# A change to a kernel

A Trainium2 kernel in raw Bass. Each change is traced through the code before it is run; then its result is given, and at the end why.

## The inputs

From the reference program:

~~~python
kernel_name = 'mk_macaron_d1_jaxref_r4_be4fd2'
~~~

The reference program's inputs, by name, type and shape:

~~~text
L0_attn_x: float32 [2, 4096, 256]
L0_attn_Wq: float32 [256, 256]
L0_attn_Wk: float32 [256, 256]
L0_attn_Wv: float32 [256, 256]
L0_attn_Wb: float32 [256, 4]
L0_attn_conv_q_w: float32 [256, 1, 4]
L0_attn_conv_k_w: float32 [256, 1, 4]
L0_attn_conv_v_w: float32 [256, 1, 4]
L0_attn_rms_w: float32 [64]
L0_attn_Wo: float32 [256, 256]
L0_ffn_gate_w: float32 [256, 8]
L0_ffn_w1: float32 [8, 256, 128]
L0_ffn_w2: float32 [8, 128, 256]
L0_ffn_w3: float32 [8, 256, 128]
~~~

## The kernel

This version passes the check below. Parts that the changes do not touch are left out, as marked.

~~~python
from contextlib import ExitStack
import concourse.bass as bass
from concourse import mybir
P = 128
B, L, DM = 2, 4096, 256
NT = B * L // P
KC = DM // P
E, HF = 8, 128
TPB = 4
TB = TPB * P
H, D, KW = 4, 64, 4
PR = H // 2
NB = NT // TPB
GB = 8
# ... lines 15 to 29 left out
def wait(eng, sem, value):
    if not (isinstance(value, int) and value <= 0):
        eng.wait_ge(sem, value)
# ... lines 33 to 66 left out
def ffn(nc, name, src, xrows, sums, others_of, kept, fresh, first_stage):
    ctx = ExitStack()
    with ctx:
# ... lines 70 to 80 left out
        before = sb("before", [P, P])
        ones = sb("ones", [P, P])
# ... lines 83 to 110 left out
        upto8 = sb("upto8", [P, 2, 2 * GB, E])
        choice = picked[:, :, GB:]
# ... lines 113 to 115 left out
        row = sb("row", [P, 2, GB, E])
# ... lines 117 to 149 left out
        both = pt("both", [P, 2, KC, TB])
# ... lines 151 to 174 left out
        PICK, ROWS = 11, 5
# ... lines 176 to 187 left out
        def table_row(k, which, engine, most):
            _, got = nc.values_load_multi_w_load_instructions(
                tab[0:1, which, TPB * k:TPB * (k + 1)], engines=[engine], min_val=0, max_val=most,
                skip_runtime_bounds_check_because="the table holds sums of at most seven ones, and rows of the lists")
# ... lines 192 to 245 left out
        def _(pe):
# ... lines 247 to 255 left out
            def logits(m, h):
# ... lines 257 to 259 left out
                for j in range(TPB):
                    c = (TPB * h + j) * E
                    for q in range(KC):
                        last = pe.matmul(lg[:, c:c + E], xT[:, h, q, j * P:(j + 1) * P], gws[:, q, :],
                                         start=(h == 0 and j == 0 and q == 0), stop=(q == KC - 1),
                                         skip_group_check=True)
                last.then_inc(lg_done, 1)
            def positions(m):
                pe.wait_ge(consts, CONSTS)
                pe.wait_ge(mask_ready, m + 1)
                wait(pe, row_part, ROWS * m)
                pe.matmul(pos[:, 0:2 * GB * E], before[:], choice.rearrange("p r j e -> p r (j e)"),
                          start=True, stop=False, skip_group_check=True)
                pe.matmul(pos[:, 0:2 * GB * E], ones[:],
                          upto8[:, :, GB - 1:2 * GB - 1].rearrange("p r j e -> p r (j e)"),
                          start=False, stop=True, skip_group_check=True)
                pe.matmul(pos[:, 2 * GB * E:2 * (GB + 1) * E], ones[:], upto8[:, :, 2 * GB - 1, :],
                          start=False, stop=True, skip_group_check=True).then_inc(pos_done, 1)
# ... lines 278 to 287 left out
            def up(k, experts):
# ... lines 289 to 292 left out
                for j in range(TPB):
                    for t, (a, b) in enumerate(TERMS):
                        for q in range(KC):
                            last = pe.matmul(hp[:, j, :], (xhi, xlo)[b][:, k % 2, q, j * P:(j + 1) * P],
                                             ws[:, bass.ds(experts[j], 1), a, q].rearrange("p o d -> p (o d)"),
                                             start=(j % 2 == 0 and t == 0 and q == 0), stop=(t == 2 and q == KC - 1),
                                             skip_group_check=True)
# ... lines 300 to 309 left out
            def down(k, experts):
# ... lines 311 to 313 left out
                for j in range(TPB):
                    for t, (a, b) in enumerate(TERMS):
                        last = pe.matmul(yb[:, j, :], (hhi, hlo)[b][:, k % 2, j * P:(j + 1) * P],
                                         ws[:, bass.ds(experts[j], 1), a, 2].rearrange("p o d -> p (o d)"),
                                         start=(j % 2 == 0 and t == 0), stop=(t == 2), skip_group_check=True)
                last.then_inc(down_done, 1)
            if first_stage:
# ... lines 321 to 326 left out
                for m in range(NG):
# ... lines 328 to 330 left out
                    positions(m)
# ... lines 332 to 351 left out
        def _(dve):
# ... lines 353 to 372 left out
            def choose(m):
                n = PICK * m
# ... lines 375 to 386 left out
                dve.tensor_tensor(choice[:, 0], first[:], over(rank1[:]), ALU.is_equal).then_inc(pick, 1)
                dve.wait_ge(pick, n + 3)
                dve.scalar_tensor_tensor(others[:], choice[:, 0], -3.0e38, lsub[:, :, 0:E], ALU.mult, ALU.add)\
# ... lines 390 to 399 left out
                dve.tensor_tensor(choice[:, 1], ranked[:], over(rank2[:]), ALU.is_equal).then_inc(pick, 1)
                dve.wait_ge(pick, n + 9)
                dve.tensor_tensor(upto2[:, :, GB:], choice, picked[:, :, GB - 1:2 * GB - 1], ALU.add).then_inc(pick, 1)
# ... lines 403 to 406 left out
                dve.tensor_tensor(upto8[:, :, GB:], upto4[:, :, GB:], upto4[:, :, GB - 4:2 * GB - 4], ALU.add)\
# ... lines 408 to 424 left out
            def places(m):
                n = ROWS * m
                dve.wait_ge(pos_done, m + 1)
                dve.tensor_tensor(row[:], pos[:, 0:2 * GB * E].rearrange("p (r j e) -> p r j e", r=2, e=E),
# ... lines 429 to 433 left out
                dve.tensor_tensor(chosen[:], choice, row[:], ALU.mult).then_inc(row_part, 1)
# ... lines 435 to 439 left out
            def tile_table():
                end = nextrow[:, NG % 2] if first_stage else kept.ends[:]
                if first_stage:
                    dve.wait_ge(row_part, ROWS * NG)
# ... lines 444 to 508 left out
            if first_stage:
# ... lines 510 to 512 left out
                for buf in (picked, upto2, upto4, upto8):
# ... lines 514 to 554 left out
        def _(act):
# ... lines 556 to 559 left out
            def exps(m):
                act.wait_ge(pick, PICK * m + 5)
# ... lines 562 to 568 left out
            def scaled(k):
# ... lines 570 to 574 left out
                for j in range(TPB):
                    row = xin[:, k % 5, j]
                    last = act.activation(xs[:, k % 2, j], row[:, 0:DM], ACT.Identity, scale=row[:, c:c + 1],
                                          bias=row[:, c + 1:c + 2])
# ... lines 579 to 632 left out
        def _(pool):
# ... lines 634 to 639 left out
            def scatter(m):
                pool.wait_ge(row_part, ROWS * (m + 1))
# ... lines 642 to 649 left out
            def put(k):
                pool.wait_ge(to_ready, k + 1)
                wait_results(pool, k + 1)
                adds = k >= NSP and others_of is None
# ... lines 654 to 662 left out
            if first_stage:
# ... lines 664 to 669 left out
                pool.memset(before[:], 1.0).then_inc(consts, 1)
                pool.wait_ge(consts, 1)
                pool.affine_select(out=before[:], in_=before[:], compare_op=ALU.is_ge, fill=0.0, base=-1,
                                   pattern=[[1, P]], channel_multiplier=-1).then_inc(consts, 1)
                pool.memset(ones[:], 1.0).then_inc(consts, 1)
# ... lines 675 to 699 left out
def attention(nc, name, src, others_of, mid_x, dst, xrows, n_dram, i_dram, r_dram, kept, fresh):
    ctx = ExitStack()
    NS = L // P
# ... lines 703 to 706 left out
    with ctx:
# ... lines 708 to 777 left out
        before = sb("before", [P, P])
        ones = sb("ones", [P, P])
# ... lines 780 to 802 left out
        upto8 = sb("upto8", [P, 2, 2 * GB, E])
        choice = picked[:, :, GB:]
        lsum = sb("lsum", [P, GB])
        scl = sb("scl", [P, 2, GB])
        row = sb("row", [P, 2, GB, E])
# ... lines 808 to 815 left out
        sc = pt("sc", [P, 2, 512])
# ... lines 817 to 844 left out
        (gT_done, gT_ready, glg_done, glg_read, gstats_part, gmv_ready, gvar_ready, grstd_ready, gnorm_part, gpick,
         gmask_ready, gexp_ready, gscl_part, gscl_ready, gpos_done, grow_part, grow_made, xg_loaded, gscattered) = (
            sem(n) for n in ("gT_done", "gT_ready", "glg_done", "glg_read", "gstats_part", "gmv_ready", "gvar_ready",
                             "grstd_ready", "gnorm_part", "gpick", "gmask_ready", "gexp_ready", "gscl_part",
                             "gscl_ready", "gpos_done", "grow_part", "grow_made", "xg_loaded", "gscattered"))
# ... lines 850 to 856 left out
        SOLVE = 2 * SB - 2
        R16 = 16 * 6
        ZEROED = 10
        NORM, PICK, ROWS = 4, 13, 5
        def after(f):
            m, par, turn = f
            return m + 1, (par + 1) % 4, turn + par % 2
        def steps_of(eng, body):
            def go(i, c, f, g, t, s, u, v):
                body(*(((4 * i + c + d), (c + d) % 4, 2 * i + (c + d) // 2) if on else None
                       for d, on in ((3, f), (2, g), (1, t), (0, s), (-1, u))),
                     ((i - 1 if c > 0 else i - 2), c) if v else None)
            for c in range(1, 4):
                go(-1, c, True, c > 1, c > 2, False, False, False)
            for i in range(2):
                for c in range(4):
                    go(i, c, True, True, True, True, i + c > 0, i > 0 and c > 0)
            with eng.Fori(2, NS // 4 - 1) as i:
                for c in range(4):
                    go(i, c, True, True, True, True, True, True)
# ... lines 877 to 883 stand in the diff
                wait(sp, sem, value)
                pass_by(sp, passed)
            def store_x(f):
                m, par, _ = f
                hold(x_ready, m + 1)
                sp.dma_start(mid_v[m], xin[:, par]).then_inc(x_stored, 16)
            def load_residual(st):
                m, par, _ = st
                hold(stored, 16 * (m - 1))
                hold(gT_done, m - 1)
                hold(gmv_ready, m - 1)
                hold(x_stored, 16 * (m + 1))
                sp.dma_start(xres[:, par % 2], mid_v[m]).then_inc(res_loaded, 16)
            def store_result(st):
                m, par, _ = st
                hold(y_read, m + 1)
                sp.dma_start(o_v[m], xres[:, par % 2]).then_inc(stored, 16)
            def load_batch(v):
                n = v[0]
                hold(stored, 64 * (n + 1))
# ... lines 904 to 936 left out
            def body(f, g, t, s, u, v):
                more = f and not (isinstance(f[0], int) and f[0] + 1 >= NS)
# ... lines 939 to 955 left out
            hold(stored, 16 * NS)
            hold(gscattered, 16 * 2 * NT)
        @block.tensor
        def _(pe):
# ... lines 960 to 968 left out
            def project(out, w, col, start):
                for k, (a, b) in enumerate(TERMS):
                    for q in range(KC):
                        last = pe.matmul(out, w[:, a, q, col], (xhi, xlo)[b][:, q, :], skip_group_check=True,
# ... lines 973 to 1013 left out
            def gram(g, q):
# ... lines 1015 to 1017 left out
                for s in range(2):
# ... lines 1019 to 1021 left out
                    for h in range(2):
                        last = pe.matmul(tp[:, s, h * 2 * P:(h + 1) * 2 * P], kx[:, q, s, h, :],
                                         kq[:, par, q, s], start=(h == 0), stop=True, skip_group_check=True)
                    last.then_inc(gram_done[s], 1)
            def first_products16(t):
                m, par, _ = t
                pe.wait_ge(r16_ready, R16 * (m + 1))
                for s in range(2):
                    pe.wait_ge(gram_read[s], min(PR * (m + 2), PR * NS) if isinstance(m, int) else PR * (m + 2))
                pe.wait_ge(n16_ready, m + 1)
                for i in range(4):
                    last = pe.matmul(tp[:, 0, i * P:(i + 1) * P], n16[:, i], r16b[:, i],
                                     start=(i == 0), stop=True, skip_group_check=True)
                last.then_inc(x16_done, 1)
            def second_products16(t):
                m, par, _ = t
                pe.wait_ge(x16_ready, m + 1)
                for i in range(4):
                    last = pe.matmul(tp[:, 1, 0:P], i16[:, i], x16[:, i], start=(i == 0), stop=(i == 3),
                                     skip_group_check=True)
                last.then_inc(u16_done, 1)
            def first_products32(t):
# ... lines 1044 to 1054 left out
                for s in range(2):
                    for j in range(2):
                        last = pe.matmul(tp[:, 0, (2 * s + j) * P:(2 * s + j + 1) * P],
                                         n32[:, s, j], r32b[:, j, s],
                                         start=(s == 0 and j == 0), stop=True, skip_group_check=True)
                last.then_inc(x32_done, 1)
            def second_products32(t):
# ... lines 1062 to 1064 left out
                for s in range(2):
                    for j in range(2):
                        last = pe.matmul(tp[:, 0, s * P:(s + 1) * P], i32[:, s, j], x32[:, s, j],
                                         start=(s == 0 and j == 0), stop=(j == 1), skip_group_check=True)
                last.then_inc(u32_done, 1)
            def first_products64(t):
# ... lines 1071 to 1074 left out
                for s in range(2):
                    for h in range(H):
                        pe.transpose(tp[0:64, s, h * 64:(h + 1) * 64], tu[0:64, s, h, 0:64], ident[0:64, 0:64])
                    for h in range(H):
                        last = pe.matmul(tp[0:64, s, 2 * P + h * 64:2 * P + (h + 1) * 64],
                                         nn[:, par % 2, s, h, 0:64], tu[:, s, h, P // 2:],
                                         start=(h == 0), stop=True, skip_group_check=True)
                    last.then_inc(tx_done[s], 1)
            def second_products64(t):
                m, par, _ = t
                for s in range(2):
                    pe.wait_ge(tx_ready[s], m + 1)
                    pass_by(pe, passed)
                    for h in range(H):
                        last = pe.matmul(tp[0:64, s, h * 64:(h + 1) * 64], tt[0:64, s, h], x64[0:64, s, h],
                                         start=(h == 0), stop=True, skip_group_check=True)
                    last.then_inc(u64_done[s], 1)
            def column_sums():
                pe.wait_ge(g_set, 3)
                pe.wait_ge(g_loaded, 16)
                for q in range(KC):
                    last = pe.matmul(sc[:, 1, 0:E], ones[:], gws[:, q, :], start=(q == 0), stop=(q == KC - 1),
                                     skip_group_check=True)
                last.then_inc(colsum_done, 1)
            def gate_turn(u):
                m, par, _ = u
                pe.wait_ge(y_read, m + 1)
                for s in range(2):
                    pe.wait_ge(s_ready[s], m + 3 if not isinstance(m, int) else min(m + 3, NS + 1))
                pass_by(pe, passed)
                for q in range(KC):
                    for s in range(2):
                        last = pe.transpose(sc[:, 0, (2 * q + s) * P:(2 * q + s + 1) * P],
                                            xres[:, par % 2, s, q * P:(q + 1) * P], ident[:])
                last.then_inc(gT_done, 1)
            def gate_products(u):
                m = u[0]
                pe.wait_ge(gT_ready, m + 1)
                wait(pe, glg_read, m)
                for s in range(2):
                    for q in range(KC):
# ... lines 1116 to 1129 stand in the diff
            def state_in(st, v):
# ... lines 1131 to 1141 stand in the diff
                    last.then_inc(ks_done[s], 1)
            def out_in(st):
                m, par, _ = st
                wait(pe, y_read, m)
                for s in range(2):
                    for r in range(PR):
                        pe.matmul(ob[:, s * DM + r * P:s * DM + (r + 1) * P], kq[:, par, r, s, 1, :],
                                  state[:, s, r, :], start=(s == 0 and r == 0), stop=False, skip_group_check=True)
            def mids(st):
                m, par, _ = st
                for s in range(2):
                    pe.wait_ge(r_ready[s], m + 1)
                    pe.wait_ge(tc_ready[s], m + 1)
                    for h in range(H):
                        r = h // 2
                        last = pe.matmul(sc[:, s, h * P:(h + 1) * P], tc[:, s, h, :], vn[:, par, s, r * P:(r + 1) * P],
                                         start=(h == 0), stop=True, skip_group_check=True)
                    last.then_inc(mid_done[s], 1)
            def state_out(st):
                m, par, _ = st
                for s in range(2):
                    pe.wait_ge(mid_ready[s], m + 1)
                    mm = mid[:, s].rearrange("p h (g d) -> p (h g) d", d=D)
                    for r in range(PR):
                        last = pe.matmul(sc[:, s, r * P:(r + 1) * P], ktok[:, par, s, r * P:(r + 1) * P],
                                         mm[:, 4 * r:4 * r + 4:3, :], start=(r == 0), stop=True,
                                         skip_group_check=True)
                    last.then_inc(ds_done[s], 1)
            def outputs(st):
                m, par, _ = st
                for s in range(2):
                    pe.wait_ge(mid_ready[s], m + 1)
                    for h in range(H):
                        r = h // 2
                        last = pe.matmul(ob[:, s * DM + r * P:s * DM + (r + 1) * P], at[:, par, s, h, :],
                                         mid[:, s, h, :], start=False, stop=(h % 2 == 1), skip_group_check=True)
# ... lines 1178 to 1186 left out
            def out_project(st):
# ... lines 1188 to 1190 left out
                for s in range(2):
                    for k, (a, b) in enumerate(TERMS):
                        for r in range(PR):
                            last = pe.matmul(ob[:, s * DM:(s + 1) * DM], (othi, otlo)[b][:, r, s, :], wos[:, a, r, :],
                                             start=(s == 0 and k == 0 and r == 0), stop=(k == 2 and r == PR - 1),
                                             skip_group_check=True)
                last.then_inc(y_done, 1)
            def body(f, g, t, s, u, v):
                if s:
                    state_in(s, v)
                if g:
                    if isinstance(g[0], int) and g[0] == 0:
# ... lines 1203 to 1217 left out
                    qkv(f, 0)
                    beta_rows(f)
                if t:
                    second_products16(t)
                if f:
                    qkv(f, 1)
                if t:
                    first_products32(t)
                if s:
                    out_turn(s)
                if f:
                    qkv(f, 2)
                if t:
                    second_products32(t)
                if f:
                    beta_turn(f)
                if s:
                    state_out(s)
                if t:
# ... lines 1237 to 1251 stand in the diff
        @block.vector
        def _(dve):
            def norm_stats(f):
                m, par, turn = f
                dve.wait_ge(x_ready, m + 1)
                wait(dve, xn_ready, m)
                for s in range(2):
                    dve.bn_stats(stats[:, s, :], xin[:, par, s, :]).then_inc(stats_part, 1)
                dve.wait_ge(stats_part, 2 * (m + 1))
                pass_by(dve, passed)
                for s in range(2):
                    last = dve.bn_aggr(mv[:, s, :], stats[:, s, :])
                last.then_inc(stats_ready, 1)
            def norm_in(f):
                m, par, turn = f
                dve.wait_ge(rstd_ready, m + 1)
                wait(dve, xT_done, m)
                for s in range(2):
                    last = dve.tensor_scalar(xn[:, s, :], xin[:, par, s, :], mv[:, s, 0:1], rstd[:, s:s + 1],
                                             ALU.subtract, ALU.mult)
                last.then_inc(xn_ready, 1)
            def x_low(f):
                m = f[0]
                dve.wait_ge(xhi_ready, m + 1)
                dve.tensor_tensor(xlo[:].rearrange("p c t -> p (c t)"), fr[:, 0, :],
                                  xhi[:].rearrange("p c t -> p (c t)").bitcast(F32), ALU.subtract).then_inc(xlo_ready, 1)
# ... lines 1278 to 1370 left out
            def remainder(st):
                m, par, _ = st
                for s in range(2):
                    dve.wait_ge(ks_done[s], m + 1)
                    dve.wait_ge(vn_ready, m + 1)
                    dve.tensor_tensor(vn[:, par, s, :], vn[:, par, s, :], sc[:, s, 0:DM], ALU.subtract)\
                       .then_inc(r_ready[s], 1)
            def state_add(st):
                m = st[0]
                for s in range(2):
                    dve.wait_ge(ds_done[s], m + 1)
                    d = sc[:, s, 0:DM].rearrange("p (r c) -> p r c", c=P)
# ... lines 1383 to 1401 left out
                m = st[0]
                dve.wait_ge(othi_ready, m + 1)
                dve.tensor_tensor(otlo[:].rearrange("p r s t -> p (r s t)"), ob[:],
                                  othi[:].rearrange("p r s t -> p (r s t)").bitcast(F32), ALU.subtract)\
                   .then_inc(otlo_ready, 1)
            def residual(st):
                m, par, _ = st
                dve.wait_ge(y_done, m + 1)
                dve.wait_ge(res_loaded, 16 * (m + 1))
                x = xres[:, par % 2].rearrange("p s d -> p (s d)")
                dve.tensor_tensor(x, ob[:], x, ALU.add).then_inc(y_read, 1)
            def gate_stats(u):
                m, par, _ = u
                dve.wait_ge(y_read, m + 1)
                pass_by(dve, passed)
                for s in range(2):
                    dve.bn_stats(gstats[:, s, :], xres[:, par % 2, s, :]).then_inc(gstats_part, 1)
                dve.wait_ge(gstats_part, 2 * (m + 1))
                pass_by(dve, passed)
# ... lines 1421 to 1429 stand in the diff
                return t.unsqueeze(2).broadcast_to([P, GB, E])
            def of_tiles(t):
                return t.unsqueeze(1).broadcast_to([P, GB, E])
            def gate_norm(v):
                n = v[0]
                if isinstance(n, int) and n == 0:
                    dve.wait_ge(g_set, 6)
                    dve.wait_ge(colsum_ready, 1)
                    dve.wait_ge(zeroed, 1 + ZEROED)
                dve.wait_ge(grstd_ready, n + 1)
                pass_by(dve, passed)
                dve.tensor_tensor(gshift[:].rearrange("p (c s) -> p c s", s=2), gmv[:, :, :, 0],
                                  grstd[:].rearrange("p (c s) -> p c s", s=2), ALU.mult).then_inc(gnorm_part, 1)
                dve.wait_ge(glg_read, 4 * (n + 1))
                dve.tensor_tensor(gscaled[:], glg[:], over(grstd[:]), ALU.mult).then_inc(gnorm_part, 1)
                dve.wait_ge(gnorm_part, NORM * n + 1)
# ... lines 1446 to 1452 stand in the diff
                dve.tensor_reduce(lmax[:], gnormed[:], AX.X, ALU.max).then_inc(gpick, 1)
                dve.wait_ge(gpick, k + 1)
                wait(dve, gexp_ready, n)
                dve.tensor_tensor(lsub[:, :, 0:E], gnormed[:], over(lmax[:]), ALU.subtract).then_inc(gpick, 1)
                dve.wait_ge(gpick, k + 2)
                dve.scalar_tensor_tensor(first[:], lsub[:, :, 0:E], 0.0, of_tiles(rank[:]), ALU.is_ge, ALU.mult)\
                   .then_inc(gpick, 1)
                dve.wait_ge(gpick, k + 3)
                dve.tensor_reduce(rank1[:], first[:], AX.X, ALU.max).then_inc(gpick, 1)
# ... lines 1462 to 1467 stand in the diff
                dve.wait_ge(gpick, k + 6)
                dve.tensor_reduce(lsub[:, :, E], others[:], AX.X, ALU.max).then_inc(gpick, 1)
                dve.wait_ge(gpick, k + 7)
                dve.tensor_tensor(second[:], others[:], over(lsub[:, :, E]), ALU.is_equal).then_inc(gpick, 1)
                dve.wait_ge(gpick, k + 8)
                dve.tensor_tensor(ranked[:], second[:], of_tiles(rank[:]), ALU.mult).then_inc(gpick, 1)
                dve.wait_ge(gpick, k + 9)
# ... lines 1475 to 1480 stand in the diff
                dve.tensor_tensor(upto4[:, :, GB:], upto2[:, :, GB:], upto2[:, :, GB - 2:2 * GB - 2], ALU.add)\
                   .then_inc(gpick, 1)
                dve.wait_ge(gpick, k + 13)
                dve.tensor_tensor(upto8[:, :, GB:], upto4[:, :, GB:], upto4[:, :, GB - 4:2 * GB - 4], ALU.add)\
                   .then_inc(gmask_ready, 1)
            def gate_scores(v):
                n = v[0]
                dve.wait_ge(gexp_ready, n + 1)
                dve.tensor_reduce(lsum[:], lexp[:, :, 0:E], AX.X, ALU.add).then_inc(gscl_part, 1)
                dve.wait_ge(gscl_part, 2 * n + 1)
                dve.reciprocal(scl[:, 0], lsum[:]).then_inc(gscl_part, 1)
                dve.wait_ge(gscl_part, 2 * n + 2)
                dve.tensor_tensor(scl[:, 1], lexp[:, :, E], scl[:, 0], ALU.mult).then_inc(gscl_ready, 1)
            def gate_row_ends(v):
                n = v[0]
                factors, addends = (xg[:, :, DM + 1 + k:DM + 5:2] for k in range(2))
                scores = scl[:].rearrange("p r j -> p j r")
                wait(dve, gscattered, 16 * 2 * GB * n)
                pass_by(dve, passed)
                dve.tensor_scalar(xg[:, :, DM], xg[:, :, DM], 4.0 * P, None, ALU.add).then_inc(grow_made, 1)
                dve.wait_ge(gscl_ready, n + 1)
                dve.tensor_tensor(factors, scores, grstd[:].unsqueeze(2).broadcast_to([P, GB, 2]), ALU.mult)\
                   .then_inc(grow_made, 1)
                dve.scalar_tensor_tensor(addends, scores, -1.0, gshift[:].unsqueeze(2).broadcast_to([P, GB, 2]),
# ... lines 1505 to 1514 stand in the diff
                   .then_inc(grow_part, 1)
                dve.wait_ge(grow_part, ROWS * n + 2)
                dve.tensor_tensor(chosen[:], choice, row[:], ALU.mult).then_inc(grow_part, 1)
                dve.wait_ge(grow_part, ROWS * n + 3)
                dve.tensor_reduce(slot[:], chosen[:], AX.X, ALU.add).then_inc(grow_part, 1)
                dve.wait_ge(grow_part, ROWS * n + 4)
                wait(dve, gscattered, 16 * 2 * GB * n)
                dve.tensor_copy(slots[:], slot[:]).then_inc(grow_part, 1)
            def column_sums_out():
                dve.wait_ge(colsum_done, 1)
                dve.tensor_copy(colsum[:], sc[:, 1, 0:E]).then_inc(colsum_ready, 1)
            def clear_buffers():
                for s in range(2):
                    dve.memset(state[:, s], 0.0).then_inc(s_ready[s], 1)
                for buf in (mid, r16b, i16, i32, tu, r32b):
                    dve.memset(buf[:], 0.0).then_inc(zeroed, 1)
                for buf in (picked, upto2, upto4, upto8):
                    dve.memset(buf[:, :, 0:GB], 0.0).then_inc(zeroed, 1)
            def add_experts(f):
                m, par, turn = f
                dve.wait_ge(x_loaded[par % 2], 32 * (turn + 1))
                wait(dve, x_ready, m)
                pass_by(dve, passed)
                dve.tensor_tensor(xin[:, par], xin[:, par], yin[:, par % 2], ALU.add).then_inc(x_ready, 1)
            add_experts((0, 0, 0))
            norm_stats((0, 0, 0))
            norm_in((0, 0, 0))
            dve.memset(raw[:], 0.0).then_inc(zeroed, 1)
            dve.wait_ge(zeroed, 1)
            def body(f, g, t, s, u, v):
                more = f and not (isinstance(f[0], int) and f[0] + 1 >= NS)
                if g:
                    if isinstance(g[0], int) and g[0] == 0:
                        dve.wait_ge(masks, 1)
                    gram_out(g, 0)
                if f:
                    history(f)
                if s:
# ... lines 1553 to 1565 stand in the diff
                    add_experts(after(f))
                if t:
                    first_out16(t)
                if more:
                    norm_stats(after(f))
                if t:
                    second_out16(t)
                if s:
                    out_scale(s)
                if f:
                    conv(f, 0, 1)
                    conv(f, 0, 2, 3)
                if t:
                    first_out32(t)
                if f:
                    conv(f, 1, 1, 2)
                if t:
                    second_out32(t)
                if s:
                    out_low(s)
                if f:
                    conv(f, 1, 3)
                if s:
                    state_add(s)
                if f:
                    if isinstance(f[0], int) and f[0] == 0:
                        clear_buffers()
                    betas(f)
                    conv(f, 2, 1, 2)
                    conv(f, 2, 3)
                if s:
# ... lines 1597 to 1612 stand in the diff
            steps_of(dve, body)
        @block.scalar
        def _(act):
            def load_x(f):
                m, par, _ = f
                wait(act, x_stored, 16 * (m - 3))
                wait(act, x_ready, m - 1)
                pass_by(act, passed)
                act.dma_start(xin[:, par], x_v[m]).then_inc(x_loaded[par % 2], 16)
                act.dma_start(yin[:, par % 2], y_v[m]).then_inc(x_loaded[par % 2], 16)
            def x_high(f):
                m = f[0]
                act.wait_ge(xT_done, m + 1)
                wait(act, qkv_done, 3 * m)
                act.activation(xhi[:].rearrange("p c t -> p (c t)"), fr[:, 0, :], ACT.Copy).then_inc(xhi_ready, 1)
            def raw_out(f, j):
                m = f[0]
                act.wait_ge(qkv_done, 3 * m + j + 1)
                act.wait_ge(hist_ready, m + 1)
                act.activation(raw[:, j].rearrange("p r s t -> p (r s) t")[:, :, KW - 1:],
# ... lines 1633 to 1714 left out
            def mid_out(st):
                m = st[0]
                for s in range(2):
                    act.wait_ge(mid_done[s], m + 1)
                    mm = mid[:, s].rearrange("p h (g d) -> p (h g) d", d=D).rearrange("p (r g) d -> p r g d", r=PR)
                    pp = sc[:, s, :].rearrange("p (r g d) -> p r g d", r=PR, d=D)
# ... lines 1721 to 1731 left out
            def gate_turned(u):
                m = u[0]
                act.wait_ge(gT_done, m + 1)
                wait(act, glg_done, m)
                act.activation(gT[:].rearrange("p c t -> p (c t)"), sc[:, 0, :], ACT.Copy).then_inc(gT_ready, 1)
            def gate_exps(v):
                n = v[0]
                act.wait_ge(gpick, PICK * n + 7)
# ... lines 1740 to 1742 left out
            def body(f, g, t, s, u, v):
                more = f and not (isinstance(f[0], int) and f[0] + 1 >= NS)
# ... lines 1745 to 1756 left out
                    first_rows(t)
                if f:
                    beta_tanh(f)
                    tap0(f, 0)
                if t:
                    rows32(t)
                if f:
                    raw_out(f, 1)
                if t:
                    inverses32(t)
                if f:
                    tap0(f, 1)
                    raw_out(f, 2)
                    tap0(f, 2)
                if s:
                    out_high(s)
                if t:
                    first_out64(t)
                if f:
# ... lines 1776 to 1787 stand in the diff
            count = [0]
            def link(ins):
                count[0] += 1
                ins.then_inc(mask_step, 1)
                pool.wait_ge(mask_step, count[0])
            def select(view, pattern, base, mult, op=ALU.is_ge, fill=0.0):
                link(pool.affine_select(out=view, in_=view, compare_op=op, fill=fill, base=base, pattern=pattern,
                                        channel_multiplier=mult))
            def inverse_std(m):
                pool.wait_ge(stats_ready, m + 1)
                wait(pool, xn_ready, m)
                pass_by(pool, passed)
                pool.tensor_scalar(var_eps[:], mv[:, :, 1], EPS, None, ALU.add).then_inc(rstd_part, 1)
                pool.wait_ge(rstd_part, m + 1)
                pool.tensor_tensor(rstd[:], var_eps[:], powers[:, 1, 0:2], ALU.pow).then_inc(rstd_ready, 1)
            def gate_pow(v):
                n = v[0]
                pool.wait_ge(gmv_ready, 4 * (n + 1))
                wait(pool, grow_made, 3 * n)
# ... lines 1807 to 1811 left out
            def gate_scatter(v, rows):
                n = v[0]
                pool.wait_ge(grow_part, ROWS * (n + 1))
                pool.wait_ge(grow_made, 3 * (n + 1))
                pool.wait_ge(xg_loaded, 32 * (n + 1))
                pass_by(pool, passed)
                for k in rows:
                    r, j = k // GB, k % GB
                    pool.indirect_dma_start(
                        out=xrows, out_offset=bass.IndirectOffsetOnAxis(ap=slots[:, r, j:j + 1], axis=0),
                        in_=xg[:, j, :], in_offset=None).then_inc(gscattered, 16)
# ... lines 1823 to 1844 left out
            pool.memset(ones[:], 1.0).then_inc(g_set, 1)
            pool.memset(before[:], 1.0).then_inc(g_set, 1)
            pool.wait_ge(g_set, 2)
            pool.affine_select(out=before[:], in_=before[:], compare_op=ALU.is_ge, fill=0.0, base=-1,
# ... lines 1849 to 1896 left out
                pool.tensor_scalar(ovar[:], oms[:], 1.0 / D, None, ALU.mult).then_inc(ovar_part, 1)
                pool.tensor_scalar(oeps[:], ss[:, par, :, 1, :], D * EPS, None, ALU.mult).then_inc(ovar_part, 1)
                pool.wait_ge(ovar_part, 2 * m + 2)
                pool.tensor_tensor(osum[:], ovar[:], oeps[:], ALU.add).then_inc(osum_ready, 1)
                pool.wait_ge(osum_ready, m + 1)
                wait(pool, on_ready, m)
                pool.tensor_tensor(og[:], osum[:], powers[:, 1, :].rearrange("p (s h) -> p s h", s=2),
                                   ALU.pow).then_inc(og_ready, 1)
            def body(f, g, t, s, u, v):
                more = f and not (isinstance(f[0], int) and f[0] + 1 >= NS)
                if v and v[1] == 1:
                    gate_pow(v)
                if s:
                    out_factor(s)
                if more:
                    inverse_std(f[0] + 1)
                if g:
                    invert_blocks(g, 1, SB // 2 - 2)
                    invert_blocks(g, SB // 2 - 2, SB - 1)
                if f:
# ... lines 1917 to 1925 stand in the diff
        return nc.dram_tensor(n, shape, F32, kind="Internal").ap()
    first_sums, second_results = dram("first_sums", [B * L, DM]), dram("second_results", [B * L, DM])
    x1, x2 = dram("x_after_first", [B * L, DM]), dram("x_after_attention", [B * L, DM])
    xrows = dram("rows_in", [NROWS, ROW])
    n_dram, i_dram = dram("small_blocks", [8, 8, 16, 16]), dram("small_inverses", [8, 8, 16, 16])
    r_dram = dram("small_inverses_turned", [16, 8, 8, 16])
    fresh = Fresh(wq, wk, wv, wb, cq, ck, cv, rms_w, wo, gate_w, w1, w2, w3)
    flat_x, flat_out = x.rearrange("b l d -> (b l) d"), out.rearrange("b l d -> (b l) d")
    with ExitStack() as ctx:
        kept = Kept(ctx, nc)
        ffn(nc, "ffn1", flat_x, xrows, first_sums, second_results, kept, fresh, True)
        kept.clear_semaphores()
        attention(nc, "attn", first_sums, second_results, x1, x2, xrows, n_dram, i_dram, r_dram, kept, fresh)
        kept.clear_semaphores()
        ffn(nc, "ffn2", x2, xrows, flat_out, None, kept, fresh, False)
_INS = ["L0_attn_x", "L0_attn_Wq", "L0_attn_Wk", "L0_attn_Wv", "L0_attn_Wb", "L0_attn_conv_q_w", "L0_attn_conv_k_w",
        "L0_attn_conv_v_w", "L0_attn_rms_w", "L0_attn_Wo", "L0_ffn_gate_w", "L0_ffn_w1", "L0_ffn_w2", "L0_ffn_w3"]
_OUTS = [((B, L, DM), "float32")]
def kernel(**inputs):
# ... lines 1945 to 1960 left out
~~~

## The check

Each version is built for the chip and then run in the instruction-level simulator with its race detector on. The run must end, and the outputs must be finite and agree with the reference within bounds. A version can fail by a data race, a semaphore race, a deadlock, NaN or inf, wrong values, a read of memory that it has not written, or a refusal by the build. The simulator fills memory that was never written with NaN and refuses most reads of bytes that still belong to an earlier tile.

## Change 1, to the kernel above

~~~diff
--- before.py
+++ after.py
@@ -877,7 +877,8 @@
             for c in range(4):
                 go(NS // 4 - 1, c, c < 1, c < 2, c < 3, True, True, True)
             go(NS // 4, 0, False, False, False, False, True, True)
-            go(NS // 4, 1, False, False, False, False, False, True)
+            for c in range(1, 3):
+                go(NS // 4, c, False, False, False, False, False, True)
         @block.sync
         def _(sp):
             def hold(sem, value):
@@ -1116,14 +1117,13 @@
                         last = pe.matmul(sc[:, 1, s * E:(s + 1) * E], gT[:, q, s * P:(s + 1) * P], gws[:, q, :],
                                          start=(s == 0 and q == 0), stop=(q == KC - 1), skip_group_check=True)
                 last.then_inc(glg_done, 1)
-            def positions(v):
+            def positions(v, u):
                 n = v[0]
                 pe.wait_ge(gmask_ready, n + 1)
-                wait(pe, glg_read, 4 * (n + 1) + 1 if not isinstance(n, int) else min(4 * (n + 1) + 1, NS))
-                a, b = 2 * GB * E, 2 * (GB + 1) * E
-                pe.matmul(sc[:, 1, 0:a], before[:], choice.rearrange("p r j e -> p r (j e)"),
-                          start=True, stop=False, skip_group_check=True)
-                pe.matmul(sc[:, 1, 0:a], ones[:], upto8[:, :, GB - 1:2 * GB - 1].rearrange("p r j e -> p r (j e)"),
+                a, b = 2 * E + 2 * GB * E, 2 * E + 2 * (GB + 1) * E
+                pe.matmul(sc[:, 1, 2 * E:a], before[:], choice.rearrange("p r j e -> p r (j e)"),
+                          start=u is None, stop=False, skip_group_check=True)
+                pe.matmul(sc[:, 1, 2 * E:a], ones[:], upto8[:, :, GB - 1:2 * GB - 1].rearrange("p r j e -> p r (j e)"),
                           start=False, stop=True, skip_group_check=True)
                 pe.matmul(sc[:, 1, a:b], ones[:], upto8[:, :, 2 * GB - 1, :],
                           start=False, stop=True, skip_group_check=True).then_inc(gpos_done, 1)
@@ -1131,11 +1131,12 @@
                 m, par, _ = st
                 if isinstance(m, int) and m == 0:
                     pe.wait_ge(colsum_ready, 1)
-                wait(pe, glg_read, m - 1)
-                if v and v[1] == 2:
-                    pe.wait_ge(grow_part, ROWS * v[0] + 2)
                 for s in range(2):
                     pe.wait_ge(s_ready[s], m + 1)
+                    if s == 1:
+                        wait(pe, glg_read, m - 1)
+                        if v and v[1] == 3:
+                            pe.wait_ge(grow_part, ROWS * v[0] + 2)
                     for r in range(PR):
                         last = pe.matmul(sc[:, s, r * P:(r + 1) * P], kq[:, par, r, s, 0, :], state[:, s, r, :],
                                          start=(r == 0), stop=True, skip_group_check=True)
@@ -1237,15 +1238,16 @@
                     first_products64(t)
                 if s:
                     out_project(s)
+                if u:
+                    gate_turn(u)
                 if f:
                     turn_back(f)
                 if t:
                     second_products64(t)
                 if u:
-                    gate_turn(u)
                     gate_products(u)
-                if v and v[1] == 1:
-                    positions(v)
+                if v and v[1] == 2:
+                    positions(v, u)
                 if t and isinstance(t[0], int) and t[0] == 0:
                     column_sums()
             steps_of(pe, body)
@@ -1421,9 +1423,11 @@
                 for s in range(2):
                     last = dve.bn_aggr(gmv[:, par, s, :], gstats[:, s, :])
                 last.then_inc(gmv_ready, 1)
-            def gate_products_out(u):
+            def gate_products_out(u, v):
                 m, par, _ = u
                 dve.wait_ge(glg_done, m + 1)
+                if v and v[1] == 2:
+                    dve.wait_ge(gpos_done, v[0] + 1)
                 dve.tensor_copy(glg[:, 2 * par:2 * par + 2].rearrange("p j e -> p (j e)"), sc[:, 1, 0:2 * E])\
                    .then_inc(glg_read, 1)
             def over(t):
@@ -1446,7 +1450,7 @@
                 dve.tensor_tensor(gcorr[:], over(gshift[:]), of_tiles(colsum[:]), ALU.mult).then_inc(gnorm_part, 1)
                 dve.wait_ge(gnorm_part, NORM * n + 3)
                 dve.tensor_tensor(gnormed[:], gscaled[:], gcorr[:], ALU.subtract).then_inc(gnorm_part, 1)
-            def gate_choose(v):
+            def gate_first(v):
                 n = v[0]
                 k = PICK * n
                 dve.wait_ge(gnorm_part, NORM * (n + 1))
@@ -1462,6 +1466,9 @@
                 dve.wait_ge(gpick, k + 4)
                 wait(dve, gpos_done, n)
                 dve.tensor_tensor(choice[:, 0], first[:], over(rank1[:]), ALU.is_equal).then_inc(gpick, 1)
+            def gate_second(v):
+                n = v[0]
+                k = PICK * n
                 dve.wait_ge(gpick, k + 5)
                 dve.scalar_tensor_tensor(others[:], choice[:, 0], -3.0e38, lsub[:, :, 0:E], ALU.mult, ALU.add)\
                    .then_inc(gpick, 1)
@@ -1475,6 +1482,9 @@
                 dve.tensor_reduce(rank2[:], ranked[:], AX.X, ALU.max).then_inc(gpick, 1)
                 dve.wait_ge(gpick, k + 10)
                 dve.tensor_tensor(choice[:, 1], ranked[:], over(rank2[:]), ALU.is_equal).then_inc(gpick, 1)
+            def gate_sums(v):
+                n = v[0]
+                k = PICK * n
                 dve.wait_ge(gpick, k + 11)
                 dve.tensor_tensor(upto2[:, :, GB:], choice, picked[:, :, GB - 1:2 * GB - 1], ALU.add).then_inc(gpick, 1)
                 dve.wait_ge(gpick, k + 12)
@@ -1505,10 +1515,10 @@
                                          ALU.mult, ALU.mult).then_inc(grow_made, 1)
             def gate_places(v):
                 n = v[0]
-                a, b = 2 * GB * E, 2 * (GB + 1) * E
+                a, b = 2 * E + 2 * GB * E, 2 * E + 2 * (GB + 1) * E
                 dve.wait_ge(gpos_done, n + 1)
                 wait(dve, grow_part, ROWS * n)
-                dve.tensor_tensor(row[:], sc[:, 1, 0:a].rearrange("p (r j e) -> p r j e", r=2, e=E),
+                dve.tensor_tensor(row[:], sc[:, 1, 2 * E:a].rearrange("p (r j e) -> p r j e", r=2, e=E),
                                   kept.ends[:].unsqueeze(2).broadcast_to([P, 2, GB, E]), ALU.add).then_inc(grow_part, 1)
                 dve.wait_ge(grow_part, ROWS * n + 1)
                 dve.tensor_tensor(kept.ends[:], kept.ends[:], sc[:, 1, a:b].rearrange("p (r e) -> p r e", r=2), ALU.add)\
@@ -1553,13 +1563,15 @@
                     remainder(s)
                 if g:
                     gram_out(g, 1)
+                if f:
+                    x_low(f)
                 if v and v[1] == 1:
                     gate_norm(v)
-                    gate_choose(v)
+                    gate_first(v)
+                if v and v[1] == 2:
+                    gate_sums(v)
                 if u:
                     gate_stats(u)
-                if f:
-                    x_low(f)
                 if s:
                     out_norm(s)
                 if more:
@@ -1597,16 +1609,20 @@
                     residual(s)
                 if t:
                     scale_inverse(t)
+                if v and v[1] == 1:
+                    gate_second(v)
+                if t:
                     second_out64(t)
                 if more:
                     norm_in(after(f))
+                if v and v[1] == 2:
+                    gate_scores(v)
+                    gate_row_ends(v)
                 if f:
                     norms(f)
                 if u:
-                    gate_products_out(u)
-                if v and v[1] == 1:
-                    gate_scores(v)
-                    gate_row_ends(v)
+                    gate_products_out(u, v)
+                if v and v[1] == 2:
                     gate_places(v)
                 if t and isinstance(t[0], int) and t[0] == 0:
                     column_sums_out()
@@ -1776,12 +1792,13 @@
                     silus(f, 0)
                     silus(f, 1)
                     silus(f, 2)
+                if u:
+                    gate_turned(u)
+                if f:
                     lone_keys(f)
                     squares(f)
                 if v and v[1] == 1:
                     gate_exps(v)
-                if u:
-                    gate_turned(u)
             steps_of(act, body)
         @block.gpsimd
         def _(pool):
@@ -1917,9 +1934,8 @@
                     key_norms(f)
                     values(f)
                 if v and v[1] != 1:
-                    gate_scatter(v, {2: range(6), 3: range(6, 11), 0: range(11, 16)}[v[1]])
-                elif v and isinstance(v[0], int) and v[0] == NS // 4 - 1:
-                    gate_scatter(v, range(16))
+                    last = isinstance(v[0], int) and v[0] == NS // 4 - 1
+                    gate_scatter(v, range(16) if last else {2: range(4), 3: range(4, 10), 0: range(10, 16)}[v[1]])
             steps_of(pool, body)
 def build(nc, x, wq, wk, wv, wb, cq, ck, cv, rms_w, wo, gate_w, w1, w2, w3, out):
     def dram(n, shape):
~~~

### Trace

**Step 1. The diff in order.**
- `steps_of`: the tail gains `go(8, 2, ...)`. NS = 32, so NS // 4 = 8.
- PE `positions(v, u)`: columns in `sc[:, 1]` shift from 0:144 to 16:160, `start=u is None`, and the `glg_read` wait goes.
- PE `state_in`: the `glg_read` and `grow_part` waits move to s == 1, and the batch condition becomes v[1] == 3.
- PE body: `gate_turn` moves before `turn_back`, and `positions` moves to v[1] == 2.
- DVE `gate_products_out(u, v)`: gains a `gpos_done` wait.
- DVE `gate_choose` becomes `gate_first`, `gate_second` and `gate_sums`.
- DVE `gate_places`: reads the shifted columns.
- DVE body: `x_low` moves up and the gate parts are spread over steps 1 and 2.
- ACT body: `gate_turned` moves before `lone_keys`.
- Pool body: scatters become 4, 6 and 6, or all 16 for the last batch.

**Step 2. Which batches run.** At (i, c), u is 4i+c-1. v is (i-1, c) for c > 0 and (i-2, 0) for c = 0. The first v is (0,1) at i = 1, then (0,2), (0,3), and (0,0) at i = 2. The last trips are (6,1), (6,2), (6,3) at i = 7, (6,0) at i = 8 together with u = 31, then (7,1), and now (7,2). Batch 6 scatters 4+6+6 = 16. Batch 7 tests `last` true at (7,2) and scatters 16; at (7,1) it scatters none. The total is 8·16 = 128 = 2·NT, which meets `hold(gscattered, 16 * 2 * NT)`. In the `Fori`, n is symbolic, so `last` is False there, as it should be.

**Step 3. Accumulation bits in bank sc[:, 1].** Does a `before` product without start add onto stale data? At (i,2), u exists for i = 1 to 7. `gate_products(u)` runs immediately before, with `start=(s == 0 and q == 0)`. The Trainium skill's PSUM page says that such a matmul clears the bits of the whole bank over the written quadrants. Its own outputs set bits only on columns 0:16. `before` then overwrites 16:144, `ones` adds to it, and the third product overwrites 144:160. At (8,2), u is None and start is True, so the clear comes from `before` itself. The offsets are a = 16+128 = 144 and b = 160, 640 bytes inside the 2 KiB bank. `gate_places` uses the same a and b, and 128 columns fit `r=2, e=E` with j = 8.

**Step 4. Bank conflict when logits are copied out.** After `glg_done` the PE goes straight on to `positions` in the same bank. DVE at c = 2 first runs `dve.wait_ge(gpos_done, v[0] + 1)`, so the read starts after the third product completes. At other c, wherever the next step has an `s`, the next PE write to bank 1 is `state_in` s = 1. For s = 4i+3 it waits `glg_read` 4i+2, which is the copy of u = 4i+1 from step (i,2). Both sides are ordered.

**Step 5. Position sums against the next writer.** `gate_places(n)` makes its two PSUM reads as grow_part increments 5n+1 and 5n+2. At (i,3), `state_in` has v = (n,3) and waits `ROWS * v[0] + 2` before s = 1. At (7,3) v is present, so batch 6 is covered. Batch 7 has no later bank writer in this stage.

**Step 6. The wait dropped from positions.** At (8,2) no `gate_products` stands ahead. Can `before` hit bank 1 while DVE copies u = 31? `gmask_ready` 8 comes from `gate_sums(7)`, which follows `gate_norm(7)`, and that waits `glg_read` 32. In middle trips `gate_products` itself waits `glg_read, m`. The order remains.

**Step 7. Bank 0 without the glg_read wait.** `state_in` s = 0 overwrites the transposes that ACT copies in `gate_turned`. PE already passed `pe.wait_ge(gT_ready, m + 1)` in the previous step's `gate_products`, so that read has completed. Another reader, `state_add`, is covered by `s_ready[0]`. For m = 0, `colsum_ready` is still waited.

**Step 8. gate_turn earlier.** It waits `s_ready` m+3 on both s. The initial memset gives 1 and `state_add(m+1)` gives m+3, so current-step reads of both sc banks are over. At u = 31, min(34, 33) = 33 is reached. `state_add` stands before `betas` in DVE order and needs only `ds_done` from the earlier `state_out`. `gate_turned` sits after `silus`, whose convolutions do not use `turn_back` in any printed line. `turn_back` itself is left out, so its PSUM target is unseen; no printed line puts it in sc.

**Step 9. Counts of gpick.** `gate_first` makes 1 to 5, `gate_second` 6 to 11, and `gate_sums` makes 12, 13 and then gmask. That is PICK = 13 as before. Each part redefines n and k. `gate_exps` on ACT at v[1] == 1 waits 13n+7, which `gate_second` provides in the same step. `gate_second` waits nothing from ACT, so there is no circle. At (8,1) it lies outside `if t`, so it runs.

**Step 10. Values carried into step 2.** `gate_row_ends` now reads `grstd` and `gshift` one step later. Pool rewrites `grstd` in `gate_pow(n+1)` after `wait(pool, grow_made, 3 * n)` with the new n, which covers all three row-end operations. `gshift` is rewritten by DVE at (i+1,1); the third grow_made gates that same pow, and `gate_norm` waits `grstd_ready`. `gmv[:, 0]` is overwritten by `gate_stats(4i)` after `gate_first`, which waits all NORM steps. Was `lexp` freed? ACT's next write needs gpick 7 of the next batch, behind `gate_row_ends`' wait on `gscl_ready`. `lsub` is guarded by `gexp_ready, n`.

**Step 11. choice and upto8.** `positions(n)` reads them. The next `gate_first` waits `gpos_done, n` before writing `choice[:, 0]`, and all later parts follow it on DVE. `chosen` reads choice at (i,2), and `gate_places` waits its completion before `slot`, ahead of the next batch.

**Step 12. Pool at the end of (i,2).** Scatter waits `ROWS * (n + 1)`, made at the end of DVE's same step. DVE waits `gpos_done`; PE waits `gmask_ready`, made early in that step, and `gT_ready`. The scatter is last in the Pool body, so nothing of this step stands behind it. `slots` and xg of batch n-1 are held by `gscattered` 256n, fully issued by (i,0). The `load_batch` call on SP is left out. Batch 7 formerly had only (7,1), so loading there fits, but a repeated call at (7,2) cannot be excluded from the print.

**Step 13. x_low earlier.** It waits `xhi_ready`, made by `x_high` from `xT_done` and `qkv_done` alone. No printed gate output of the same step feeds those, so the exchange adds no circle.

**Step 14. Weighing.** No printed line leaves an access open. The riskiest new access is the three products in `sc[:, 1, 16:160]` beside the logits. It is closed by the start in `gate_products`, `dve.wait_ge(gpos_done, v[0] + 1)`, and the v[1] == 3 wait in `state_in`. The forecast is a pass, with the remaining doubt in the unseen SP body and `turn_back`.

Verdict before the run: it passes the check (chance of passing: 86 in 100).

### Result

The version passed the check. It also gave the right result on a Trainium2 chip.

## Why change 1 passed

A near version failed with a data race:

~~~text
PsumBankConflict: PSUM bank conflict (core 0): DVE READ(attn_sc) and the earlier PE WRITE(attn_sc) both use PSUM bank 6, partitions 0-31, and nothing orders them: the earlier instruction is PE instruction #3377 and engine DVE is only synchronized with PE instructions through #3374.
Prior Instruction I-15000 :  PE Matmult out=[dt.float32@attn_sc_set+656:[[1024, 128], [1, 16]]] in=[dt.float32@attn_upto8_set+120:[[256, 128], [128, 2], [1, 8]], dt.float32@attn_ones_set:[[128, 128], [1, 128]]] start_tensor_calc=False stop_tensor_calc=True tile_size=(128, 128) tile_position=(0, 0)  update:S[attn_gpos_done]++1
[cut]
~~~

From that version to this one:

~~~diff
--- before.py
+++ after.py
@@ -1424,7 +1424,9 @@
                     last = dve.bn_aggr(gmv[:, par, s, :], gstats[:, s, :])
                 last.then_inc(gmv_ready, 1)
-            def gate_products_out(u):
+            def gate_products_out(u, v):
                 m, par, _ = u
                 dve.wait_ge(glg_done, m + 1)
+                if v and v[1] == 2:
+                    dve.wait_ge(gpos_done, v[0] + 1)
                 dve.tensor_copy(glg[:, 2 * par:2 * par + 2].rearrange("p j e -> p (j e)"), sc[:, 1, 0:2 * E])\
                    .then_inc(glg_read, 1)
@@ -1620,5 +1622,5 @@
                     norms(f)
                 if u:
-                    gate_products_out(u)
+                    gate_products_out(u, v)
                 if v and v[1] == 2:
                     gate_places(v)
~~~

The riskiest place is the logits copy. After `last.then_inc(glg_done, 1)` the PE runs straight into the three `positions` products, which write columns 16:160 of `sc[:, 1]`, while DVE copies columns 0:16 of that bank. Disjoint columns do not help: by the Trainium skill's PSUM page two engines collide per bank and quadrant. In the kernel before the change, `positions` waited `glg_read` up to `4 * (n + 1) + 1`, so the copy came first. That wait is gone; now DVE waits `gpos_done` to `v[0] + 1` and copies after the last product.

The near version lacks only this wait. Its message names a PE write at `attn_sc_set+656`, which is 512 + 144, with 16 columns, taken from `attn_upto8_set+120` and carrying `attn_gpos_done`: the third product. DVE was synchronized through #3374, and #3377 is three later, so #3374 is likely the last logits product. The message names the DVE read only by its tensor, `attn_sc`. It is the `tensor_copy` into `glg`: the one added wait stands directly before it, and `gate_places` already waits `gpos_done`.

The values hold because `gate_products` starts the bank's accumulation, and at the last batch, where `u` is None, `before` starts it. `glg_read` and `grow_part` before `state_in` at s == 1 keep the next writer behind both DVE readers.

The trace in hindsight. The forecast was right. Step 4 decided it: it named the PE running on into `positions` and closed it with `dve.wait_ge(gpos_done, v[0] + 1)`, the line the near version lacks. Steps 3, 5 and 6 closed the clear, the next writer and the dropped wait. Steps 8 and 12 left `turn_back` and the caller of `load_batch` open as unprinted; the passing result settles both for this version.

To carry over. When a PSUM result moves into columns beside another result of the same bank, and the old wait between their writer and reader is dropped, check that each reading engine waits for the last matmul into that bank, not only the one that made its own columns, or that the later matmuls are still ordered after its read.
